# A change to a kernel

A Trainium2 kernel in raw Bass. Each change is traced through the code before it is run; then its result is given, and at the end why.

## The inputs

The reference program's inputs, by name, type and shape:

~~~text
x: float32 [8, 256, 128]
ctx_1024: float32 [8, 256, 128]
mask_Bx1xSxS2_ik1: int32 [8, 1, 256, 256]
mask_1x1xSxS2_ik0: int32 [1, 1, 256, 256]
g_xattn: float32 [4]
g_ffn: float32 [4]
L0_xattn_Wq: float32 [128, 128]
L0_xattn_Wk: float32 [128, 128]
L0_xattn_Wv: float32 [128, 128]
L0_ffn_gate_wi: float32 [128, 512]
L0_ffn_gate_bi: float32 [512]
L0_ffn_gate_wo: float32 [512, 128]
L0_ffn_gate_bo: float32 [128]
L0_ffn_exp_wi: float32 [8, 128, 512]
L0_ffn_exp_bi: float32 [8, 512]
L0_ffn_exp_wo: float32 [8, 512, 128]
L0_ffn_exp_bo: float32 [8, 128]
L1_xattn_adj: float32 [256, 256]
L1_xattn_Wq: float32 [128, 128]
L1_xattn_bq: float32 [128]
L1_xattn_Wk: float32 [128, 128]
L1_xattn_bk: float32 [128]
L1_xattn_Wv: float32 [128, 128]
L1_xattn_bv: float32 [128]
L1_xattn_Wo: float32 [128, 128]
L1_xattn_bo: float32 [128]
L1_ffn_w1: float32 [512, 128]
L1_ffn_b1: float32 [512]
L1_ffn_w2: float32 [128, 512]
L1_ffn_b2: float32 [128]
L2_xattn_wq: float32 [128, 128]
L2_xattn_wk: float32 [128, 128]
L2_xattn_wv: float32 [128, 128]
L2_xattn_wo: float32 [128, 128]
L2_xattn_bo: float32 [128]
L2_ffn_Wg: float32 [8, 128]
L2_ffn_W1: float32 [8, 256, 128]
L2_ffn_b1: float32 [8, 256]
L2_ffn_A1: float32 [8, 16, 128]
L2_ffn_B1: float32 [8, 256, 16]
L2_ffn_W2: float32 [8, 128, 256]
L2_ffn_b2: float32 [8, 128]
L2_ffn_A2: float32 [8, 16, 256]
L2_ffn_B2: float32 [8, 128, 16]
L2_ffn_W3: float32 [8, 256, 128]
L2_ffn_b3: float32 [8, 256]
L2_ffn_A3: float32 [8, 16, 128]
L2_ffn_B3: float32 [8, 256, 16]
L3_xattn_wi: float32 [128, 64]
L3_xattn_Wo: float32 [1024, 128]
L3_xattn_bo: float32 [128]
L3_ffn_Wm: float32 [128, 128]
L3_ffn_bm: float32 [128]
L3_ffn_expert_emb: float32 [16, 16]
L3_ffn_W1: float32 [16, 16, 64]
L3_ffn_b1: float32 [16, 64]
L3_ffn_W2: float32 [16, 64, 16]
L3_ffn_b2: float32 [16, 16]
L3_ffn_Wo: float32 [128, 128]
L3_ffn_bo: float32 [128]
~~~

## The kernel

This version passes the check below. Parts that the changes do not touch are left out, as marked.

~~~python
import math
import concourse.bass as bass
from concourse import mybir
from contextlib import ExitStack
P = 128
BATCH, S, D = 8, 256, 128
NB = 2
TURNS = BATCH // NB
NT = NB * S // P
T = NT * P
H, DH = 16, 8
X_PARTS = (0, 0, 1, 1, 0, 2)
Y_PARTS = (0, 1, 0, 1, 2, 0)
NSEG = len(X_PARTS)
HP = 2
NK = H // HP
NPB = 4
KS = P // HP
KS3 = NSEG * 16
VW = 3 * (DH + 1)
SC = DH ** -0.5
E0, F0 = 8, 512
# ... lines 23 to 25 left out
DK3 = 64
H3, E3, HD3, I3 = 8, 16, 16, 64
NEP = E3 * I3 // P
LAMBDA = 1.0507009873554804934193349852946
ALPHA = 1.6732632423543772848170429916717
EPS = 1e-5
MAGIC = 12582912.0
NEG = -1.0e30
CAP = 1.0e25
class Chain:
    def __init__(self, eng, sem):
        self.eng, self.sem, self.n = eng, sem, 0
    def __call__(self, ins):
        self.n += 1
        ins.then_inc(self.sem, 1)
        self.eng.wait_ge(self.sem, self.n)
def flamingo(nc, A, out, turns=TURNS):
    f32, bf16, i32, u32 = mybir.dt.float32, mybir.dt.bfloat16, mybir.dt.int32, mybir.dt.uint32
    ALU, ACT, AX = mybir.AluOpType, mybir.ActivationFunctionType, mybir.AxisListType
    ctx = ExitStack()
    with ctx:
        def sb(name, shape, dt=f32):
            return ctx.enter_context(nc.sbuf_tensor(name, shape, dt))
        W = {}
# ... lines 50 to 81 left out
        qS = sb("qS", [P, NK, T], bf16)
        kS = sb("kS", [P, NK, T], bf16)
        kf = sb("kf", [P, T])
        vf = sb("vf", [P, NT, D])
# ... lines 86 to 92 left out
        rc = sb("rc", [P, NT, H])
        att = sb("att", [P, NT, D])
        ctxs = att
        attT = sb("attT", [P, T])
        qf = attT
        y = sb("y", [P, NT, D])
        ex = sb("ex", [P, 4, T])
        rl = sb("rl", [P, 4, T])
        f16 = mybir.dt.float16
        pH = ex[:].rearrange("p a k -> p (a k)").bitcast(f16).rearrange("p (n k) -> p n k", n=NPB)
        pL = rl[:].rearrange("p a k -> p (a k)").bitcast(f16).rearrange("p (n k) -> p n k", n=NPB)
        hT = sb("hT", [P, 2, NC0, T])
        pT = hT[:].rearrange("p a c k -> p (a c k)").rearrange("p (n k) -> p n k", n=NPB)
        acc = sb("acc", [P, NT, D])
        mx8 = sb("mx8", [P, 32, 8])
        ix8 = sb("ix8", [P, 32, 8], u32)
        ixf = sb("ixf", [P, 32, 2])
        tw = sb("tw", [P, NT, 2])
        tws = sb("tws", [P, NT])
        oh = sb("oh", [P, 2, NT, 8])
        gw = sb("gw", [P, NT, 8])
        gT = attT[0:8, :]
        lg = y[:].rearrange("p t d -> p (t d)")
        cols = sb("cols", [P, 8, NT])
        hh = rl
        kb = qS[:].rearrange("p j k -> p (j k)")
        qh = kb[:, 0:NT * F0].rearrange("p (t f) -> p t f", t=NT)
        qhT = kb[:, NT * F0:].rearrange("p (t c k) -> p t c k", t=NT, c=NC0)
        oh16 = rl[:, 1:3, :].rearrange("p a (r e) -> p a r e", e=E3)
        gates = sb("gates", [P, 32, E3])
        gb = gates[:].rearrange("p r e -> p (r e)").bitcast(bf16)
        qx = gb[:, 0:T].rearrange("p (t d) -> p t d", t=NT)
        qxT = gb[:, T:2 * T]
        gsum = sb("gsum", [P, 32])
        GT = rl[:, 3, :]
        spread = kS[:].rearrange("p j k -> p (j k)").bitcast(f32).rearrange("p (r d) -> p r d", d=HD3)
        homes = {"hT": hT[:].rearrange("p a c k -> p (a c k)"), "qP": qS[:].rearrange("p j k -> p (j k)").bitcast(f32),
                 "kP": kS[:].rearrange("p j k -> p (j k)").bitcast(f32), "rl": rl[:].rearrange("p a k -> p (a k)"),
                 "m1": m1[:].rearrange("p t k -> p (t k)").bitcast(f32), "ex": ex[:].rearrange("p a k -> p (a k)"),
                 "xn": xn[:].rearrange("p t d -> p (t d)"), "vfree": bfull[:].rearrange("p t k -> p (t k)")}
        for name, (home, at) in SETUP_ONLY.items():
            (rows_, *free), dt = WEIGHTS[name]
            flat = homes[home][0:rows_, at:at + math.prod(free)]
            if dt == "i":
                flat = flat.bitcast(i32)
            W[name] = flat.rearrange("p (a b) -> p a b", a=free[0]) if len(free) > 1 else flat
        ps = ctx.enter_context(nc.psum_tensor("ps", [P, 8, 512], f32))
        def bank(n, width=512):
            return ps[:, n, 0:width]
        sems = {}
        nums = []
        def sem(name):
            if name not in sems:
                sems[name] = ctx.enter_context(nc.semaphore(name))
            return sems[name]
        def upto(name, a, n):
            return sem(name), PER_ATTENTION[name] * (a - (name in PROJECTED)) + n
        turn_end = sem("turn_end")
        GO = {e: sem("go_" + e) for e in ("pe", "act", "dve", "pool")}
        kept = set(sems)
        stored = sem("out_stored")
        block = ctx.enter_context(nc.Block())
        def end_turn(eng, who):
            eng.drain().then_inc(turn_end, 1)
            eng.wait_ge(GO[who], 1)
            eng.sem_clear(GO[who])
        FFN_LN = {0: 1, 1: 3, 2: 5, 3: 7}
        @block.gpsimd
        def _(pool):
            step = Chain(pool, sem("pool_step"))
            pool.memset(mhalf[:], -0.5)
# ... lines 164 to 170 left out
            with pool.Fori(0, turns):
                step = Chain(pool, sem("pool_step"))
                ln = iter(range(8))
                def root(n_ready, n):
                    pool.wait_ge(sem("var_ready"), n_ready)
                    step(pool.tensor_scalar(vare[:], vare[:], EPS, None, ALU.add))
                    pool.tensor_tensor(rstd[:], vare[:], mhalf[:], ALU.pow).then_inc(sem("rstd_ready"), 1)
                def biases():
                    for side, parts, dst, adj in ((0, 2, b1q, W["adj_q"]), (1, 3, b1k, W["adj_k"])):
# ... lines 180 to 187 left out
                        for part in range(parts):
                            last = pool.tensor_copy(dst[:, part], bfull[:])
                            step(last)
                            if part + 1 < parts:
                                step(pool.tensor_tensor(bfull[:], bfull[:], dst[:, part], ALU.subtract))
                    pool.engine_nop().then_inc(sem("l1_bias_ready"), 1)
                def split(src, part):
                    step(pool.tensor_copy(part(0), src))
                    step(pool.tensor_tensor(src, src, part(0), ALU.subtract))
                    step(pool.tensor_copy(part(1), src))
                    return pool.tensor_tensor(part(2), src, part(1), ALU.subtract)
                def keys_values(a):
                    L = f"l{a}_"
                    pool.wait_ge(*upto("kf", a, 1))
                    split(kf[:], lambda n: kp[:, n, :]).then_inc(sem("kp"), 1)
                    pool.wait_ge(*upto("vf", a, 1))
                    split(vf[:].rearrange("p t (h d) -> p (t h) d", h=H),
                          lambda n: vE[:, :, :, n, 0:DH].rearrange("p t h d -> p (t h) d"))\
                        .then_inc(sem("v_ready"), 1)
# ... lines 207 to 217 left out
                pool.wait_ge(*upto("s2", 2, 2 * NK))
                pool.tensor_copy(spread, W["ident"][:].unsqueeze(2).to_broadcast([P, P, HD3])).then_inc(sem("spread"), 1)
                for n in range(8, 11):
                    root(n, n)
                end_turn(pool, "pool")
        @block.tensor
        def _(pe):
# ... lines 225 to 239 left out
            for fc in range(NC0):
                pe.matmul(bank(4, P), W["ones"], W["l0_wo"][:, 0, fc, :], start=fc == 0, stop=fc == NC0 - 1)
            for e in range(E0):
                for fc in range(NC0):
                    last = pe.matmul(ps[0:E0, 5, 0:P], W["pick"][:, e, :], W["l0_wo"][:, e + 1, fc, :],
                                     start=e + fc == 0, stop=e == E0 - 1 and fc == NC0 - 1)
            last.then_inc(sem("colsum"), 1)
            pe.wait_ge(sem("wsum_ready"), 1)
            pe.matmul(bank(6, 2), W["ones"], wsum[:], start=True, stop=True).then_inc(sem("wabs"), 1)
            end_turn(pe, "pe")
            with pe.Fori(0, turns):
# ... lines 251 to 255 left out
                def norm_T(n):
                    pe.wait_ge(sem("xn_ready"), n + 1)
                    for t in range(NT):
                        last = pe.transpose(bank(0)[:, t * P:(t + 1) * P], xn[:, t, :], W["ident"][:])
                    last.then_inc(sem("xT_ps"), 1)
                def keys_values(a):
                    L = f"l{a}_"
                    pe.matmul(bank(6), W[L + "wk"][:], cT[:], start=True, stop=True).then_inc(sem("k_ps"), 1)
                    for t in range(NT):
                        last = pe.matmul(bank(7)[:, t * P:(t + 1) * P], cT[:, t * P:(t + 1) * P], W[L + "wv"][:],
                                         start=True, stop=True)
                    last.then_inc(sem("v_ps"), 1)
                def key_stack(a, j):
                    L = f"l{a}_"
                    if j == 0:
                        pe.wait_ge(*upto("kp", a, 1))
                        pe.wait_ge(*upto("vf", a, 1))
                    if j >= 2:
                        pe.wait_ge(*upto(("ks_act", "ks_dve")[j % 2], a, j // 2))
                    for n in range(3):
                        last = pe.matmul(bank(6 + j % 2), W["sel_y"][:, n, j, :], kp[:, n, :],
                                         start=n == 0, stop=n == 2)
                    last.then_inc(sem("ks_ps"), 1)
                def attention(a):
                    L = f"l{a}_"
# ... lines 281 to 295 left out
                    for u in range(H // 4 * NB):
# ... lines 297 to 302 left out
                        for g in range(4):
                            for n, part in enumerate(bias):
                                pe.matmul(bank(s + g), ident_b[:], part.rearrange("p t k -> p (t k)"), start=n == 0,
                                          stop=False, skip_group_check=True)
                        for qt in range(2):
                            for g in range(4):
                                j, row = 2 * quad + g // 2, 64 * (g % 2)
                                at = b * S + qt * P
                                last = pe.matmul(bank(s + g)[:, qt * S:(qt + 1) * S],
                                                 qS[row:row + KS, j, at:at + P],
                                                 kS[row:row + KS, j, b * S:(b + 1) * S],
                                                 start=not bias, stop=True, skip_group_check=bool(bias))
                        last.then_inc(sem("s1"), 1)
# ... lines 316 to 338 left out
                    for v in range(2 * NK):
# ... lines 340 to 345 left out
                        for hh_ in range(HP):
                            shift = nmT[:, b * S:(b + 1) * S].unsqueeze(1).to_broadcast([P, 2, S])
                            pe.matmul(bank(s + hh_).rearrange("p (t k) -> p t k", t=2),
                                      W["sel_m"][:, HP * j + hh_:HP * j + hh_ + 1].to_broadcast([P, P]), shift,
                                      start=True, stop=False, skip_group_check=True)
                            for part in bias:
                                pe.matmul(bank(s + hh_), ident_b[:], part.rearrange("p t k -> p (t k)"), start=False,
                                          stop=False, skip_group_check=True)
                        for kt in range(2):
                            for hh_ in range(HP):
                                row, at = 64 * hh_, b * S + kt * P
                                last = pe.matmul(bank(s + hh_)[:, kt * S:(kt + 1) * S],
                                                 kS[row:row + KS, j, at:at + P],
                                                 qS[row:row + KS, j, b * S:(b + 1) * S],
                                                 start=False, stop=True, skip_group_check=True)
                        last.then_inc(sem("s2"), 1)
                        if v >= NPB - 1:
# ... lines 363 to 383 left out
                def f0_out(e):
                    pe.wait_ge(sem("f0_h"), NC0 * (e + 1))
                    if e >= 2:
                        pe.wait_ge(sem("f0_out_read"), e - 1)
                    for t in range(NT):
                        for fc in range(NC0):
                            last = pe.matmul(bank(4 + e % 2)[:, t * P:(t + 1) * P],
                                             hT[:, e % 2, fc, t * P:(t + 1) * P], W["l0_wo"][:, e, fc, :],
                                             start=fc == 0, stop=fc == NC0 - 1)
                    last.then_inc(sem("f0_out"), 1)
# ... lines 394 to 449 left out
                def f2_out(e):
                    pe.wait_ge(sem("f2_g"), NH2 * (e + 1))
                    if e >= 2:
                        pe.wait_ge(sem("f2_out_read"), e - 1)
                    for t in range(NT):
                        for hc in range(NH2):
                            last = pe.matmul(bank(4 + e % 2)[:, t * P:(t + 1) * P],
                                             hT[:, e % 2, hc, t * P:(t + 1) * P], W["l2_w2"][:, e, hc, :],
                                             start=hc == 0, stop=hc == NH2 - 1)
                    last.then_inc(sem("f2_out"), 1)
# ... lines 460 to 491 left out
                for t in range(NT):
                    b = t // 2
                    last = pe.matmul(bank(4 + b)[:, (t % 2) * S:(t % 2 + 1) * S], attT[0:DK3, t * P:(t + 1) * P],
                                     GT[0:DK3, b * S:(b + 1) * S], start=True, stop=True)
                last.then_inc(sem("l3_s"), 1)
                pe.wait_ge(sem("l3_p"), 1)
# ... lines 498 to 513 left out
                last.then_inc(sem("l3_o_ps"), 1)
                norm_T(7)
                pe.wait_ge(sem("xT_ready"), n_T(7))
                pe.wait_ge(sem("x_done"), 7)
                pe.matmul(bank(1), W["l3_wm"][:], xT[:], start=True, stop=True).then_inc(sem("f3_h_ps"), 1)
                pe.wait_ge(sem("f3_h"), 1)
                for t in range(NT):
                    last = pe.matmul(bank(3)[:, t * P:(t + 1) * P], qf[:, t * P:(t + 1) * P], W["l3_emb"][:],
                                     start=True, stop=True)
                last.then_inc(sem("f3_lg"), 1)
                pe.wait_ge(sem("f3_hp"), 1)
                for h in range(H3):
                    if h >= 4:
                        pe.wait_ge(sem(("f3_hs_act", "f3_hs_dve")[h % 2]), h // 2 - 1)
                    for n in range(3):
                        last = pe.matmul(ps[0:KS3, 4 + h % 4, :], W["sel_h"][:, n, h, :], qp[:, n, :],
                                         start=n == 0, stop=n == 2)
                    last.then_inc(sem("f3_hs_ps"), 1)
                pe.wait_ge(sem("f3_hs_act"), H3 // 2)
                pe.wait_ge(sem("f3_hs_dve"), H3 // 2)
                def f3_out(n):
                    w, ep = divmod(n, NEP // 2)
                    pe.wait_ge(sem("f3_mid"), n + 1)
                    if ep == 0 and w >= 2:
                        pe.wait_ge(sem("f3_prod"), w - 1)
                    pe.matmul(ps[32 * ep:32 * ep + 32, 4 + w % 2, :], W["l3_w2"][:, n % NEP, :],
                              hT[:, 0, n % 4, :], start=True, stop=True).then_inc(sem("f3_out"), 1)
                def f3_spread(w):
                    if w == 0:
                        pe.wait_ge(sem("f3_gate"), 1)
                        for t in range(NT):
                            last = pe.transpose(bank(6)[:, t * P:(t + 1) * P],
                                                gates[:, 8 * t:8 * t + 8, :].rearrange("p h e -> p (h e)"),
                                                W["ident"][:])
                        last.then_inc(sem("f3_gT_ps"), 1)
                        pe.wait_ge(sem("f3_gT"), 1)
                        pe.wait_ge(sem("spread"), 1)
                    if w >= 2:
                        pe.wait_ge(sem("f3_gr"), w - 1)
                    pe.matmul(bank(6 + w % 2), spread[:, 8 * w:8 * w + 8, :].rearrange("p r d -> p (r d)"), GT, start=True, stop=True).then_inc(sem("f3_gr_ps"), 1)
                    if w == 0:
                        pe.matmul(bank(3), W["l3_b2"][:], GT, start=True, stop=False)
                def f3_sum(w):
                    pe.wait_ge(sem("f3_prod"), w + 1)
                    h = w // 2
                    pe.matmul(bank(3), W["sum_o"][:, P - HD3 * (h + 1):2 * P - HD3 * (h + 1)], ex[:, 2 + w % 2, :],
                              start=False, stop=w == 2 * H3 - 1).then_inc(sem("f3_sum"), 1)
                def f3_step(m):
                    f3_out(m)
                    w, ep = divmod(m, NEP // 2)
                    if ep == NEP // 2 - 1:
                        f3_spread(w)
                        if w >= 1:
                            f3_sum(w - 1)
                for n in range(H3 * NEP):
                    h, ep = divmod(n, NEP)
                    if n >= 3:
                        pe.wait_ge(sem("f3_mid"), n - 2)
                    pe.matmul(bank(n % 3), w1s[:, ep * P:(ep + 1) * P], qS[0:KS3, h, :], start=True, stop=True)\
                      .then_inc(sem("f3_in"), 1)
                    if n >= 2:
                        f3_step(n - 2)
                f3_step(H3 * NEP - 2)
                f3_step(H3 * NEP - 1)
                f3_sum(2 * H3 - 1)
                pe.wait_ge(sem("f3_cT"), 1)
                for t in range(NT):
                    last = pe.matmul(bank(1)[:, t * P:(t + 1) * P], attT[:, t * P:(t + 1) * P], W["l3_fo"][:],
                                     start=True, stop=True)
                last.then_inc(sem("f3_o_ps"), 1)
                end_turn(pe, "pe")
        @block.scalar
        def _(act):
            act.wait_ge(sem("weights_loaded"), 16 * N_WEIGHTS)
            act.activation(tg[:], W["g"][:], ACT.Tanh).then_inc(sem("tg_ready"), 1)
            act.activation(ident_b[:], W["ident"][:], ACT.Copy)
            end_turn(act, "act")
            with act.Fori(0, turns):
                act.wait_ge(sem("cT_ps"), 1)
                act.activation(cT[:], bank(3), ACT.Copy).then_inc(sem("cT_ready"), 1)
                def norm_T(n):
                    act.wait_ge(sem("xT_ps"), n_T(n))
                    act.activation(xT[:], bank(0), ACT.Copy).then_inc(sem("xT_ready"), 1)
                def keys(a):
                    L = f"l{a}_"
                    act.wait_ge(*upto("k_ps", a, 1))
                    if a == 1:
                        ins = act.activation(kf[:], bank(6), ACT.Identity, bias=W["l1_bk"][:])
                    else:
                        ins = act.activation(kf[:], bank(6), ACT.Copy if a else ACT.Relu)
                    ins.then_inc(sem("kf"), 1)
                def key_stack(a, j):
                    L = f"l{a}_"
                    act.wait_ge(*upto("ks_ps", a, j + 1))
                    act.activation(kS[:, j, :], bank(6 + j % 2), ACT.Copy).then_inc(sem("ks_act"), 1)
                def attention(a):
                    L = f"l{a}_"
                    norm_T(LN_OF_ATT[a])
                    act.wait_ge(*upto("q_ps", a, 1))
                    if a == 1:
                        ins = act.activation(qf[:], bank(1), ACT.Identity, bias=q_bias[:], scale=SC)
                    else:
                        ins = act.activation(qf[:], bank(1), ACT.Copy if a else ACT.Relu, scale=SC)
                    ins.then_inc(sem("qf"), 1)
                    for j in range(0, NK, 2):
                        act.wait_ge(*upto("qs_ps", a, j + 1))
                        act.activation(qS[:, j, :], bank(2 + j % 4), ACT.Copy).then_inc(sem("qs_act"), 1)
                    act.wait_ge(*upto("max_T", a, 1))
                    act.activation(nmT[0:2 * H, :], ps[0:2 * H, 0, :].bitcast(bf16)[:, 0:T], ACT.Copy)\
                       .then_inc(sem("nmT"), 1)
                    for v in range(2 * NK):
# ... lines 625 to 633 left out
                    if a:
                        act.wait_ge(*upto("attT_ps", a, 1))
                        act.activation(attT[:], bank(0), ACT.Copy).then_inc(sem("attT"), 1)
                keys(0)
                for j in range(0, NK, 2):
# ... lines 639 to 642 left out
                for n in range(NC0 * (E0 + 1)):
                    act.wait_ge(sem("f0_in"), n + 1)
                    if n >= 4:
                        act.wait_ge(sem("f0_h"), n - 3)
                    act.activation(ex[:, n % 4, :], bank(n % 4), ACT.Exp, bias=l0_exp_bias[:, n:n + 1])
                    act.activation(rl[:, n % 4, :], bank(n % 4), ACT.Relu, bias=W["l0_bi"][:, n:n + 1])\
                       .then_inc(sem("f0_act"), 1)
                    e, fc = divmod(n, NC0)
                    if fc == 0 and e >= 2 and e % 2 == 0:
                        key_stack(1, e - 2)
                act.wait_ge(sem("f0_gT_ps"), 1)
                act.activation(gT, ps[0:8, 7, :], ACT.Copy).then_inc(sem("f0_gT"), 1)
                attention(1)
                keys(2)
                act.wait_ge(sem("f1_qxT_ps"), 1)
                act.activation(qxT, bank(0).bitcast(bf16)[:, 0:T], ACT.Copy).then_inc(sem("f1_qxT"), 1)
                for j in range(0, NK, 2):
                    key_stack(2, j)
# ... lines 661 to 666 left out
                for t in range(NT):
                    act.wait_ge(sem("f1_qhT_ps"), t + 1)
                    act.activation(qhT[:, t].rearrange("p c k -> p (c k)"), bank(1 + t).bitcast(bf16)[:, 0:F0],
                                   ACT.Copy).then_inc(sem("f1_qhT"), 1)
                attention(2)
                norm_T(5)
                act.wait_ge(sem("f2_gap"), 1)
                act.activation(tw[:, :, 1], tws[:], ACT.Exp).then_inc(sem("f2_gap_exp"), 1)
                for n in range(NH2 * E2):
                    act.wait_ge(sem("f2_h1"), n + 1)
                    if n >= 2:
                        act.wait_ge(sem("f2_g"), n - 1)
                    act.activation(ex[:, n % 2, :], bank(2 * (n % 2)), ACT.Silu, bias=W["l2_bias1"][:, n:n + 1]).then_inc(sem("f2_silu"), 1)
                act.wait_ge(sem("f2_gT_ps"), 1)
                act.activation(gT, ps[0:8, 7, :], ACT.Copy).then_inc(sem("f2_gT"), 1)
                act.wait_ge(sem("l3_k_ps"), 1)
                act.activation(GT[0:DK3, :], ps[0:DK3, 1, :], ACT.Copy, scale=DK3 ** -0.5).then_inc(sem("l3_k"), 1)
                norm_T(6)
                act.wait_ge(sem("l3_q_ps"), 1)
                act.activation(attT[0:DK3, :], ps[0:DK3, 3, :], ACT.Copy).then_inc(sem("l3_q"), 1)
                act.wait_ge(sem("l3_max"), 1)
                for t in range(NT):
                    act.activation(ex[:, t // 2, (t % 2) * S:(t % 2 + 1) * S],
                                   bank(4 + t // 2)[:, (t % 2) * S:(t % 2 + 1) * S], ACT.Exp,
                                   bias=cols[:, 0, t:t + 1], accum_out=cols[:, 1, t:t + 1])\
                       .then_inc(sem("l3_exp"), 1)
                act.wait_ge(sem("l3_pT_ps"), 1)
                act.activation(pT[:, 1, 0:T], bank(6), ACT.Copy).then_inc(sem("l3_pT_act"), 1)
                norm_T(7)
                act.wait_ge(sem("f3_h_ps"), 1)
                act.activation(qf[:], bank(1), ACT.Identity, bias=W["l3_bm"][:]).then_inc(sem("f3_h"), 1)
                act.wait_ge(sem("f3_lgm"), 1)
                act.activation(gates[:].rearrange("p h e -> p (h e)"), rl[:, 0, :], ACT.Exp).then_inc(sem("f3_exp"), 1)
                for h in range(0, H3, 2):
                    act.wait_ge(sem("f3_hs_ps"), h + 1)
                    act.activation(qS[0:KS3, h, :], ps[0:KS3, 4 + h % 4, :], ACT.Copy).then_inc(sem("f3_hs_act"), 1)
                def spread(w):
                    if w == 0:
                        act.wait_ge(sem("f3_gT_ps"), 1)
                        act.activation(GT, bank(6), ACT.Copy).then_inc(sem("f3_gT"), 1)
                    act.wait_ge(sem("f3_gr_ps"), w + 1)
                    if w >= 2:
                        act.wait_ge(sem("f3_prod"), w - 1)
                    act.activation(ex[:, w % 2, :], bank(6 + w % 2), ACT.Copy).then_inc(sem("f3_gr"), 1)
                for n in range(H3 * NEP):
                    act.wait_ge(sem("f3_in"), n + 1)
                    if n >= 4:
                        act.wait_ge(sem("f3_out"), n - 3)
                    act.activation(hT[:, 0, n % 4, :], bank(n % 3), ACT.Gelu,
                                   bias=W["l3_b1"][:, n % NEP:n % NEP + 1]).then_inc(sem("f3_mid"), 1)
                    if n >= 5 and (n - 5) % 4 == 0:
                        spread((n - 5) // 4)
                spread(2 * H3 - 1)
                act.wait_ge(sem("f3_sum"), 2 * H3)
                act.activation(attT[:], bank(3), ACT.Copy).then_inc(sem("f3_cT"), 1)
                end_turn(act, "act")
        @block.vector
        def _(dve):
            step = Chain(dve, sem("dve_step"))
            dve.wait_ge(sem("weights_loaded"), 16 * N_WEIGHTS)
            for n, name in enumerate(("l1_w1", "l1_w2")):
                step(dve.tensor_reduce(wsum[:, n:n + 1], W[name], AX.X, ALU.add, apply_absolute_value=True))
            dve.engine_nop().then_inc(sem("wsum_ready"), 1)
            dve.tensor_scalar(l0_exp_bias[:], W["l0_bi"][:], math.log(ALPHA), None, ALU.add)
            dve.tensor_scalar(q_bias[:], W["l1_bq"][:], SC, None, ALU.mult)
            w = W["l3_w1"]
            step(dve.tensor_copy(w1s[:], w))
            step(dve.scalar_tensor_tensor(w, w1s[:], W["less"][0:KS3, 0:1], w, ALU.mult, ALU.add))
            step(dve.tensor_copy(w1s[:], w))
            step(dve.scalar_tensor_tensor(w, w1s[:], W["less"][0:KS3, 1:2], w, ALU.mult, ALU.add))
            dve.tensor_copy(w1s[:], w)
            dve.tensor_reduce(wo3[:], W["l3_wo"].rearrange("p n d -> p d n"), AX.X, ALU.add)
            for m, name in enumerate(("l2_w1", "l2_w3")):
                dve.wait_ge(sem("lora"), m + 1)
                w = W[name][:].rearrange("p e h -> p (e h)")
                dve.tensor_tensor(w, w, ps[:, 4 * m:4 * m + 4, :].rearrange("p n k -> p (n k)"), ALU.add)\
                   .then_inc(sem("merged"), 1)
            dve.wait_ge(sem("lora"), 3)
            w = W["l2_w2"][:].rearrange("p e c d -> p (e c d)")
            dve.tensor_tensor(w, w, ps[:, 0:4, :].rearrange("p n k -> p (n k)"), ALU.add)
            dve.wait_ge(sem("colsum"), 1)
            dve.scalar_tensor_tensor(l0_gate_bo[:], bank(4, P), -LAMBDA * ALPHA, W["l0_gbo"], ALU.mult, ALU.add)
            dve.scalar_tensor_tensor(l0_exp_bo[:], ps[0:E0, 5, 0:P], -LAMBDA * ALPHA, W["l0_ebo"],
                                     ALU.mult, ALU.add)
            dve.wait_ge(sem("wabs"), 1)
            step(dve.tensor_scalar(wmean[:], bank(6, 2), 1.0 / (D * F0), 1e-5, ALU.mult, ALU.max))
            step(dve.reciprocal(wscale[:], wmean[:]))
            for n, (name, dst) in enumerate((("l1_w1", w1q), ("l1_w2", w2q))):
                step(dve.tensor_scalar(W[name], W[name], wscale[:, n:n + 1], -1.0, ALU.mult, ALU.max))
# ... lines 756 to 760 left out
            with dve.Fori(0, turns):
                step = Chain(dve, sem("dve_step"))
                roots = [0]
                def root():
                    roots[0] += 1
                    dve.wait_ge(sem("rstd_ready"), roots[0])
                def layernorm():
# ... lines 768 to 775 left out
                    for t in range(NT):
                        ins = dve.tensor_scalar(xn[:, t, :], x[:, t, :], mv[:, t, 0:1], rstd[:, t:t + 1],
                                                ALU.subtract, ALU.mult)
                    ins.then_inc(sem("xn_ready"), 1)
                def add_projected(banks_, bias, n, gate):
                    step(dve.tensor_tensor(y[:], banks_.rearrange("p (t d) -> p t d", t=NT),
                                           bias[:].unsqueeze(1).to_broadcast([P, NT, D]), ALU.add))
                    dve.scalar_tensor_tensor(x[:], y[:], tg[:, gate:gate + 1], x[:], ALU.mult, ALU.add)\
                       .then_inc(sem("x_done"), 1)
                    dve.wait_ge(sem("x_done"), n)
                def values(a):
                    L = f"l{a}_"
                    dve.wait_ge(*upto("v_ps", a, 1))
                    src = bank(7).rearrange("p (t d) -> p t d", t=NT)
                    if a == 0:
                        ins = dve.tensor_scalar(vf[:], src, 0.0, None, ALU.max)
                    elif a == 1:
                        ins = dve.tensor_tensor(vf[:], src, W["l1_bv"][:].unsqueeze(1).to_broadcast([P, NT, D]), ALU.add)
                    else:
                        ins = dve.tensor_copy(vf[:], src)
                    ins.then_inc(sem("vf"), 1)
                def key_stack(a, j):
                    L = f"l{a}_"
                    dve.wait_ge(*upto("ks_ps", a, j + 1))
                    dve.tensor_copy(kS[:, j, :], bank(6 + j % 2)).then_inc(sem("ks_dve"), 1)
                def split(src):
                    rest = acc[:].rearrange("p t d -> p (t d)")
                    step(dve.tensor_copy(qp[:, 0, :], src))
                    step(dve.tensor_tensor(rest, src, qp[:, 0, :], ALU.subtract))
                    step(dve.tensor_copy(qp[:, 1, :], rest))
                    return dve.tensor_tensor(qp[:, 2, :], rest, qp[:, 1, :], ALU.subtract)
                def attention(a):
                    L = f"l{a}_"
# ... lines 809 to 821 left out
                    step(dve.tensor_scalar(nmp[:, :, 0, :], nm[:], CAP, None, ALU.min))
                    dve.scalar_tensor_tensor(nmp[:, :, 1, :], nm[:], CAP, nmp[:, :, 0, :], ALU.min, ALU.subtract)\
                       .then_inc(sem("max_parts"), 1)
                    for v in range(2 * NK):
# ... lines 826 to 828 left out
                        if not HIGH_BY_ACT(v):
                            step(dve.tensor_copy(pH[:, v % NPB, :], pT[:, v % NPB, :]))
                        dve.tensor_tensor(pL[:, v % NPB, :], pT[:, v % NPB, :], pH[:, v % NPB, :], ALU.subtract)\
                           .then_inc(sem("p_low"), 1)
                    dve.wait_ge(*upto("pv", a, 2 * NK))
# ... lines 834 to 841 left out
                    if a == 0:
# ... lines 843 to 845 left out
                        dve.wait_ge(sem("x_done"), 1)
                    else:
                        ins.then_inc(sem("att_ready"), 1)
                        dve.wait_ge(*upto("o_ps", a, 1))
                        add_projected(bank(1), W[L + "bo"], 2 * a + 1, a)
                def top2(src, n):
                    for r in range(n):
                        ins = dve.max(mx8[:, r, :], src[:, r, :])
                    step(ins)
                    for r in range(n):
                        ins = dve.max_index(ix8[:, r, :], mx8[:, r, :], src[:, r, :])
                    step(ins)
                    step(dve.tensor_copy(ixf[:, 0:n, :], ix8[:, 0:n, 0:2]))
                def expert_weights(done):
                    for k in range(2):
                        dve.tensor_tensor(oh[:, k], W["iota"][:, 0:8].unsqueeze(1).to_broadcast([P, NT, 8]),
                                          ixf[:, 0:NT, k].unsqueeze(2).to_broadcast([P, NT, 8]), ALU.is_equal)\
                           .then_inc(sem("dve_step"), 1)
                    step.n += 2
                    dve.wait_ge(step.sem, step.n)
                    for k in range(2):
                        ins = dve.tensor_tensor(oh[:, k], oh[:, k], tw[:, :, k].unsqueeze(2).to_broadcast([P, NT, 8]),
                                                ALU.mult)
                    step(ins)
                    dve.tensor_tensor(gw[:], oh[:, 0], oh[:, 1], ALU.add).then_inc(sem(done), 1)
                def expert_sum(read, n):
                    for t in range(NT):
                        src = bank(4 + (n[0]) % 2)[:, t * P:(t + 1) * P]
                        if n[1] == 0:
                            ins = dve.tensor_scalar(acc[:, t, :], src, gw[:, t, n[1]:n[1] + 1], None, ALU.mult)
                        else:
                            ins = dve.scalar_tensor_tensor(acc[:, t, :], src, gw[:, t, n[1]:n[1] + 1],
                                                           acc[:, t, :], ALU.mult, ALU.add)
                    ins.then_inc(sem(read), 1)
# ... lines 880 to 903 left out
                for e in range(E0 + 2):
                    if e <= E0:
                        for fc in range(NC0):
                            n = NC0 * e + fc
                            dve.wait_ge(sem("f0_act"), n + 1)
                            if e >= 2 and fc == 0:
                                dve.wait_ge(sem("f0_out"), e - 1)
                            dve.scalar_tensor_tensor(hT[:, e % 2, fc, :], ex[:, n % 4, :], ALPHA, rl[:, n % 4, :],
                                                     ALU.min, ALU.add).then_inc(sem("f0_h"), 1)
                    if e == 1:
# ... lines 914 to 925 left out
                        dve.wait_ge(sem("f0_gate"), 1)
                    if e >= 2 and e % 2 == 1:
                        key_stack(1, e - 2)
                    if e >= 2:
# ... lines 930 to 972 left out
                top2(lgv, NT)
                dve.tensor_tensor(tws[:], mx8[:, 0:NT, 1], mx8[:, 0:NT, 0], ALU.subtract)\
                   .then_inc(sem("f2_gap"), 1)
                dve.wait_ge(sem("f2_gap_exp"), 1)
# ... lines 977 to 981 left out
                for e in range(E2 + 1):
                    if e < E2:
                        for hc in range(NH2):
                            n = NH2 * e + hc
                            dve.wait_ge(sem("f2_silu"), n + 1)
                            dve.wait_ge(sem("f2_h3"), n + 1)
                            if e >= 2 and hc == 0:
                                dve.wait_ge(sem("f2_out"), e - 1)
                            dve.scalar_tensor_tensor(hT[:, e % 2, hc, :], bank(2 * (n % 2) + 1),
                                                     W["l2_bias3"][:, n:n + 1], ex[:, n % 2, :],
                                                     ALU.add, ALU.mult).then_inc(sem("f2_g"), 1)
                    if e >= 1:
# ... lines 994 to 1011 left out
                step(dve.reciprocal(cols[:, 2, :], cols[:, 1, :]))
                for t in range(NT):
                    ins = dve.tensor_scalar(pT[:, 0, t * S:(t + 1) * S], ex[:, t // 2, (t % 2) * S:(t % 2 + 1) * S],
                                            cols[:, 2, t:t + 1], None, ALU.mult)
                ins.then_inc(sem("l3_p"), 1)
                dve.wait_ge(sem("l3_pT_ps"), 2)
                dve.tensor_copy(pT[:, 1, T:2 * T], bank(7)).then_inc(sem("l3_pT_dve"), 1)
                dve.wait_ge(sem("l3_head_ps"), 1)
                dve.tensor_tensor(lg[0:DK3, :], ps[0:DK3, 1, :], attT[0:DK3, :], ALU.add).then_inc(sem("l3_head"), 1)
                dve.wait_ge(sem("l3_o_ps"), 1)
                add_projected(bank(2), W["l3_bo"], 7, 3)
                layernorm()
                dve.wait_ge(sem("f3_lg"), 1)
                step(dve.tensor_copy(lg, bank(3)))
                lgv = lg.rearrange("p (r e) -> p r e", e=E3)
                step(dve.tensor_reduce(gsum[:], lgv, AX.X, ALU.max))
                dve.tensor_tensor(rl[:, 0, :].rearrange("p (r e) -> p r e", e=E3), lgv,
                                  gsum[:].unsqueeze(2).to_broadcast([P, 32, E3]), ALU.subtract)\
                   .then_inc(sem("f3_lgm"), 1)
                split(qf[:]).then_inc(sem("f3_hp"), 1)
                for h in range(1, H3, 2):
                    dve.wait_ge(sem("f3_hs_ps"), h + 1)
                    dve.tensor_copy(qS[0:KS3, h, :], ps[0:KS3, 4 + h % 4, :]).then_inc(sem("f3_hs_dve"), 1)
                top2(lgv, 32)
                for k in range(2):
                    ins = dve.tensor_tensor(oh16[:, k], W["iota"][:].unsqueeze(1).to_broadcast([P, 32, E3]),
                                            ixf[:, :, k:k + 1].to_broadcast([P, 32, E3]), ALU.is_equal)
                step(ins)
                step(dve.tensor_tensor(oh16[:, 0], oh16[:, 0], oh16[:, 1], ALU.add))
                dve.wait_ge(sem("f3_exp"), 1)
                step(dve.tensor_reduce(gsum[:], gates[:], AX.X, ALU.add))
                step(dve.reciprocal(gsum[:], gsum[:]))
                step(dve.tensor_tensor(gates[:], gates[:], oh16[:, 0], ALU.mult))
                dve.tensor_tensor(gates[:], gates[:], gsum[:].unsqueeze(2).to_broadcast([P, 32, E3]), ALU.mult)\
                   .then_inc(sem("f3_gate"), 1)
                for w in range(2 * H3):
                    dve.wait_ge(sem("f3_out"), NEP // 2 * (w + 1))
                    dve.wait_ge(sem("f3_gr"), w + 1)
                    if w >= 2:
                        dve.wait_ge(sem("f3_sum"), w - 1)
                    dve.tensor_tensor(ex[:, 2 + w % 2, :], bank(4 + w % 2), ex[:, w % 2, :], ALU.mult)\
                       .then_inc(sem("f3_prod"), 1)
                dve.wait_ge(sem("f3_o_ps"), 1)
                add_projected(bank(1), W["l3_fbo"], 8, 7)
                end_turn(dve, "dve")
        @block.sync
        def _(sp):
            for name in WEIGHTS:
                w = W[name]
                sp.dma_start(w if name in SETUP_ONLY else w[:], A[name] if WEIGHTS[name][1] != "b" else A[name].bitcast(bf16)).then_inc(
                    sem("weights_loaded"), 16)
            sp.wait_ge(sem("weights_loaded"), 16 * N_WEIGHTS)
            numbers = sorted(s.num for n, s in sems.items() if n not in kept)
            assert numbers[-1] - numbers[0] + 1 == len(numbers)
            def clear():
                sp.wait_ge(turn_end, 4)
                sp.sem_clear(turn_end)
                sp.sem_clear(range(numbers[0], numbers[-1] + 1))
                for e in GO:
                    sp.sem_inc(GO[e], 1)
            xv = A["x"].rearrange("(n p) d -> p n d", p=P)
            cv = A["ctx"].rearrange("(n p) d -> p n d", p=P)
            ov = out.rearrange("(n p) d -> p n d", p=P)
            mq = A["mask1_q"].rearrange("(n p) k -> p n k", p=P)
            mk = A["mask1_k"].rearrange("(n p) k -> p n k", p=P)
            clear()
            with sp.Fori(0, turns) as i:
                sp.dma_start(x[:], xv[:, bass.ds(i * NT, NT), :]).then_inc(sem("x_loaded"), 16)
                sp.dma_start(ctxs[:], cv[:, bass.ds(i * NT, NT), :]).then_inc(sem("ctx_loaded"), 16)
                sp.dma_start(m1[:], mq[:, bass.ds(i * NT, NT), :]).then_inc(sem("masks_loaded"), 16)
                sp.wait_ge(sem("mask_read"), 1)
                sp.wait_ge(sem("masks_loaded"), 16)
                sp.dma_start(m1[:], mk[:, bass.ds(i * NT, NT), :]).then_inc(sem("masks_loaded"), 16)
                sp.wait_ge(sem("x_done"), 8)
                sp.dma_start(ov[:, bass.ds(i * NT, NT), :], x[:]).then_inc(sem("out_stored"), 16)
                sp.wait_ge(sem("out_stored"), 16)
                clear()
def HIGH_BY_ACT(v):
    return v % 2 == 0
PER_ATTENTION = {
# ... lines 1092 to 1098 left out
PROJECTED = ("att_ready", "attT_ps", "attT", "o_ps")
LN_OF_ATT = (0, 2, 4)
def n_T(n):
    return n + 1 - (n > 3)
BF16_ONE = 0x3F80
WEIGHTS = {
    "ident": ([P, P], "f"), "ones": ([P, P], "f"), "pick": ([P, E0, E0], "f"), "iota": ([P, E3], "f"),
    "less": ([P, 2], "f"), "sum_o": ([P, 2 * P - HD3], "f"), "g": ([P, 8], "f"),
    "sel_x": ([P, 3, NK, P], "b"), "sel_y": ([P, 3, NK, P], "b"), "sel_h": ([P, 3, H3, KS3], "b"),
    "sel_m": ([P, H], "b"),
    "l0_wq": ([P, P], "f"), "l0_wk": ([P, P], "f"), "l0_wv": ([P, P], "f"),
# ... lines 1110 to 1127 left out
N_WEIGHTS = len(WEIGHTS)
SETUP_ONLY = {
    "l1_w1": ("m1", 0), "l1_w2": ("m1", F0), "l2_a1": ("hT", 0), "l2_b1": ("hT", E2 * P), "l2_a3": ("hT", E2 * (P + H2)), "l2_b3": ("qP", 0),
    "l3_w1": ("vfree", 0), "l2_a2": ("kP", 0), "l2_b2": ("rl", 0), "l3_wo": ("ex", 0),
    "mask0_q": ("rl", E2 * P), "mask0_k": ("rl", E2 * P + 2 * S),
    "ones": ("xn", 0), "l0_gbo": ("xn", P), "l0_ebo": ("xn", 2 * P), "pick": ("xn", 3 * P),
}
def layout(I):
    import numpy as np
    f = np.float32
    def rows(v):
        return np.repeat(v.reshape(1, -1), P, 0)
    def tiles(m):
        return m.reshape(2, P, -1).transpose(1, 0, 2)
    o = {"ident": np.eye(P, dtype=f), "ones": np.ones((P, P), f),
         "pick": np.repeat(np.eye(E0, dtype=f)[None], P, 0), "iota": rows(np.arange(E3, dtype=f))}
    less = np.zeros((P, 2), f)
# ... lines 1145 to 1147 left out
    o["less"] = less
    o["sum_o"] = np.zeros((P, 2 * P - HD3), f)
    o["sum_o"][:, P - HD3:P] = np.tile(np.eye(HD3, dtype=f), (P // HD3, 1))
    def select(parts, n, width, places, rows_):
        r = np.zeros((P, 3, n, rows_), np.uint16)
        for j in range(n):
            for g, place in enumerate(places):
                for c, part in enumerate(parts):
                    for d in range(width):
                        r[(j * len(places) + g) * width + d, part, j, place + c * width + d] = BF16_ONE
        return r
    o["sel_x"] = select(X_PARTS, NK, DH, (0, 64), P)
    o["sel_y"] = select(Y_PARTS, NK, DH, (0, 64), P)
    o["sel_h"] = select(X_PARTS, H3, HD3, (0,), KS3)
    o["sel_m"] = np.zeros((P, H), np.uint16)
    o["sel_m"][0:2 * H] = np.tile(np.eye(H, dtype=np.uint16) * np.uint16(BF16_ONE), (2, 1))
# ... lines 1164 to 1199 left out
    o["l3_wm"], o["l3_bm"] = I["L3_ffn_Wm"], I["L3_ffn_bm"].reshape(P, 1)
    emb = np.zeros((H3, HD3, H3, E3), f)
    for h in range(H3):
        emb[h, :, h] = I["L3_ffn_expert_emb"]
    o["l3_emb"] = emb.reshape(P, H3 * E3)
    o["l3_w1"] = np.zeros((KS3, E3 * I3), f)
    o["l3_w1"][0:NSEG * HD3] = np.tile(I["L3_ffn_W1"].transpose(1, 0, 2).reshape(HD3, E3 * I3), (NSEG, 1))
    o["l3_b1"] = I["L3_ffn_b1"].reshape(NEP, P).T
    w2 = np.zeros((2, I3, NEP, 2, HD3), f)
    for k in range(2):
        w2[k, :, :, k] = I["L3_ffn_W2"][k::2].transpose(1, 0, 2)
    o["l3_w2"] = w2.reshape(P, NEP, 32)
    b2 = np.zeros((H3, E3, H3, HD3), f)
    for h in range(H3):
        b2[h, :, h] = I["L3_ffn_b2"]
    o["l3_b2"] = b2.reshape(P, P)
# ... lines 1216 to 1218 left out
def kernel(**inputs):
    import numpy as np
    import concourse.bacc as bacc
    from concourse.bass_utils import run_bass_kernel_spmd as run
    nc = bacc.Bacc("TRN2", target_bir_lowering=False, num_devices=1)
    arrays = {k: np.ascontiguousarray(v) for k, v in layout({k: np.asarray(v) for k, v in inputs.items()}).items()}
    A = {k: nc.dram_tensor("in_" + k, v.shape, mybir.dt.from_np(v.dtype), kind="ExternalInput").ap()
         for k, v in arrays.items()}
    out = nc.dram_tensor("out_x", (BATCH * S, D), mybir.dt.float32, kind="ExternalOutput").ap()
    flamingo(nc, A, out)
    r = run(nc, [{"in_" + k: v for k, v in arrays.items()}], core_ids=[0])
    return r.results[0]["out_x"].reshape(BATCH, S, D)
~~~

## The check

Each version is built for the chip and then run in the instruction-level simulator with its race detector on. The run must end, and the outputs must be finite and agree with the reference within bounds. A version can fail by a data race, a semaphore race, a deadlock, NaN or inf, wrong values, a read of memory that it has not written, or a refusal by the build. The simulator fills memory that was never written with NaN and refuses most reads of bytes that still belong to an earlier tile.

## Change 1, to the kernel above

~~~diff
--- before.py
+++ after.py
@@ -125,7 +125,9 @@
         qxT = gb[:, T:2 * T]
         gsum = sb("gsum", [P, 32])
         GT = rl[:, 3, :]
-        spread = kS[:].rearrange("p j k -> p (j k)").bitcast(f32).rearrange("p (r d) -> p r d", d=HD3)
+        kb16 = kS[:].rearrange("p j k -> p (j k)").bitcast(f16)
+        spread = kb16[:, 0:P * HD3].rearrange("p (r d) -> p r d", d=HD3)
+        GTh, GTl = (kb16[:, P * HD3 + n * T:P * HD3 + (n + 1) * T] for n in range(2))
         homes = {"hT": hT[:].rearrange("p a c k -> p (a c k)"), "qP": qS[:].rearrange("p j k -> p (j k)").bitcast(f32),
                  "kP": kS[:].rearrange("p j k -> p (j k)").bitcast(f32), "rl": rl[:].rearrange("p a k -> p (a k)"),
                  "m1": m1[:].rearrange("p t k -> p (t k)").bitcast(f32), "ex": ex[:].rearrange("p a k -> p (a k)"),
@@ -547,24 +549,26 @@
                                                 W["ident"][:])
                         last.then_inc(sem("f3_gT_ps"), 1)
                         pe.wait_ge(sem("f3_gT"), 1)
+                        pe.wait_ge(sem("f3_gT_low"), 1)
                         pe.wait_ge(sem("spread"), 1)
                     if w >= 2:
                         pe.wait_ge(sem("f3_gr"), w - 1)
-                    pe.matmul(bank(6 + w % 2), spread[:, 8 * w:8 * w + 8, :].rearrange("p r d -> p (r d)"), GT, start=True, stop=True).then_inc(sem("f3_gr_ps"), 1)
+                    ones = spread[:, 8 * w:8 * w + 8, :].rearrange("p r d -> p (r d)")
+                    pe.matmul(bank(6 + w % 2), ones, GTh, start=True, stop=False)
+                    pe.matmul(bank(6 + w % 2), ones, GTl, start=False, stop=True).then_inc(sem("f3_gr_ps"), 1)
                     if w == 0:
                         pe.matmul(bank(3), W["l3_b2"][:], GT, start=True, stop=False)
-                def f3_sum(w):
-                    pe.wait_ge(sem("f3_prod"), w + 1)
-                    h = w // 2
-                    pe.matmul(bank(3), W["sum_o"][:, P - HD3 * (h + 1):2 * P - HD3 * (h + 1)], ex[:, 2 + w % 2, :],
-                              start=False, stop=w == 2 * H3 - 1).then_inc(sem("f3_sum"), 1)
+                def f3_sum(h):
+                    pe.wait_ge(sem("f3_head"), h + 1)
+                    pe.matmul(bank(3), W["sum_o"][:, P - HD3 * (h + 1):2 * P - HD3 * (h + 1)], ex[:, 2 + h % 2, :],
+                              start=False, stop=h == H3 - 1).then_inc(sem("f3_sum"), 1)
                 def f3_step(m):
                     f3_out(m)
                     w, ep = divmod(m, NEP // 2)
                     if ep == NEP // 2 - 1:
                         f3_spread(w)
-                        if w >= 1:
-                            f3_sum(w - 1)
+                        if w >= 2 and w % 2 == 0:
+                            f3_sum(w // 2 - 1)
                 for n in range(H3 * NEP):
                     h, ep = divmod(n, NEP)
                     if n >= 3:
@@ -575,7 +579,7 @@
                         f3_step(n - 2)
                 f3_step(H3 * NEP - 2)
                 f3_step(H3 * NEP - 1)
-                f3_sum(2 * H3 - 1)
+                f3_sum(H3 - 1)
                 pe.wait_ge(sem("f3_cT"), 1)
                 for t in range(NT):
                     last = pe.matmul(bank(1)[:, t * P:(t + 1) * P], attT[:, t * P:(t + 1) * P], W["l3_fo"][:],
@@ -703,6 +707,7 @@
                 def spread(w):
                     if w == 0:
                         act.wait_ge(sem("f3_gT_ps"), 1)
+                        act.activation(GTh, bank(6), ACT.Copy).then_inc(sem("f3_gT_high"), 1)
                         act.activation(GT, bank(6), ACT.Copy).then_inc(sem("f3_gT"), 1)
                     act.wait_ge(sem("f3_gr_ps"), w + 1)
                     if w >= 2:
@@ -717,7 +722,7 @@
                     if n >= 5 and (n - 5) % 4 == 0:
                         spread((n - 5) // 4)
                 spread(2 * H3 - 1)
-                act.wait_ge(sem("f3_sum"), 2 * H3)
+                act.wait_ge(sem("f3_sum"), H3)
                 act.activation(attT[:], bank(3), ACT.Copy).then_inc(sem("f3_cT"), 1)
                 end_turn(act, "act")
         @block.vector
@@ -1044,13 +1049,25 @@
                 step(dve.tensor_tensor(gates[:], gates[:], oh16[:, 0], ALU.mult))
                 dve.tensor_tensor(gates[:], gates[:], gsum[:].unsqueeze(2).to_broadcast([P, 32, E3]), ALU.mult)\
                    .then_inc(sem("f3_gate"), 1)
+                dve.wait_ge(sem("f3_gT_high"), 1)
+                dve.tensor_tensor(GTl, bank(6), GTh, ALU.subtract).then_inc(sem("f3_gT_low"), 1)
+                unit = rl[:, 0, :]
                 for w in range(2 * H3):
+                    h = w // 2
                     dve.wait_ge(sem("f3_out"), NEP // 2 * (w + 1))
                     dve.wait_ge(sem("f3_gr"), w + 1)
-                    if w >= 2:
-                        dve.wait_ge(sem("f3_sum"), w - 1)
-                    dve.tensor_tensor(ex[:, 2 + w % 2, :], bank(4 + w % 2), ex[:, w % 2, :], ALU.mult)\
-                       .then_inc(sem("f3_prod"), 1)
+                    if w % 2 == 0:
+                        if h >= 2:
+                            dve.wait_ge(sem("f3_sum"), h - 1)
+                        dve.tensor_tensor(ex[:, 2 + h % 2, :], bank(4), ex[:, 0, :], ALU.mult)\
+                           .then_inc(sem("f3_prod"), 1)
+                    else:
+                        dve.tensor_tensor(unit, bank(5), ex[:, 1, :], ALU.mult).then_inc(sem("f3_prod"), 1)
+                        dve.wait_ge(sem("f3_prod"), w + 1)
+                        dve.tensor_tensor(ex[:, 2 + h % 2, :], ex[:, 2 + h % 2, :], unit, ALU.add)\
+                           .then_inc(sem("f3_head"), 1)
+                        if w + 1 < 2 * H3:
+                            dve.wait_ge(sem("f3_head"), h + 1)
                 dve.wait_ge(sem("f3_o_ps"), 1)
                 add_projected(bank(1), W["l3_fbo"], 8, 7)
                 end_turn(dve, "dve")
~~~

### Trace

1. The hunks, in order.
- Allocation: `spread` becomes an f16 view of `kS`. `GTh` and `GTl` are f16 views behind it.
- PE `f3_spread`: adds a wait on `f3_gT_low`, and two f16 matmuls replace one fp32 matmul into bank 6 or 7.
- PE `f3_sum`: indexed by head, it waits on `f3_head`, reads `ex[:, 2 + h % 2, :]` and accumulates into bank 3. It is called at even w >= 2 and once at the end.
- ACT `spread(0)`: adds a copy bank 6 -> `GTh` with `f3_gT_high`, before the copy bank 6 -> `GT`. The last wait becomes `f3_sum >= H3`.
- DVE: adds `GTl = bank(6) - GTh` with `f3_gT_low`. The products of a pair are added through `unit = rl[:, 0, :]`, with `f3_head`.

2. Does the layout fit? `kS` holds 8 * 512 = 4096 two-byte elements per partition. `spread` takes 128 * 16 = 2048, `GTh` takes 2048..2559 and `GTl` takes 2560..3071. Nothing overlaps, and no SBUF is added. The pool copy still names `spread`, so it converts 0/1 values to f16, exactly.

3. Can `GTh` or `GTl` overwrite keys still in use? ACT writes `GTh` after `act.wait_ge(sem("f3_gT_ps"), 1)`. PE issues that transpose after attention 2's matmuls, and the Trainium skill's TensorE page says matmuls complete in program order. DVE's `GTl` write follows `f3_gT_high`, so it inherits that order. The key stacks were written before those matmuls. The pool writes a disjoint part. This place is clean, as far as printed lines show.

4. Are the new operands legal? The stationary and moving operands are both f16. `bank(6)` is the only PSUM input of the DVE subtract, `GTh` is in SBUF, and the f16 output is in SBUF. The accumulation flags are start then stop on one bank with the same footprint. In the pair, `ones` is 128 columns and the output is 512 fp32, one bank.

5. Does PE read `GTh`, `GTl` and `GT` only when written? It waits for `f3_gT`, which the `GT` copy raises, and `f3_gT_low`, raised by a DVE subtract that itself waited for `f3_gT_high`. All three are covered. Bank 6 is overwritten only after both of its readers have completed, through the same two waits. The b2 matmul still reads the fp32 `GT`.

6. How are those two readers of bank 6 ordered against each other? ACT's lines are:
`act.activation(GTh, bank(6), ACT.Copy).then_inc(sem("f3_gT_high"), 1)`
`act.activation(GT, bank(6), ACT.Copy).then_inc(sem("f3_gT"), 1)`
DVE's are:
`dve.wait_ge(sem("f3_gT_high"), 1)`
`dve.tensor_tensor(GTl, bank(6), GTh, ALU.subtract)`
The semaphore reaches 1 when the first copy completes. That releases DVE just as ACT starts its second copy of the same 512 columns on all 128 partitions. DVE does not wait for `f3_gT`, and ACT does not wait for `f3_gT_low`.

7. Could anything else separate them? DVE has finished the gates, because ACT's `f3_gT_ps` depends on `f3_gate`, so DVE is already parked at its wait. ACT has no wait between its copies. The overlap is therefore the usual schedule, once per turn. The Trainium skill's PSUM page states that ScalarE and VectorE accessing one bank and quadrant at once raises `PSUM_COLLISION`, read against read included, and that colliding reads mostly return wrong data. The elsewhere printed splits give the engines distinct banks: 6 for ACT and 7 for DVE in `l3_pT`, and even and odd banks in `f2`. This is an unordered bank conflict.

8. Does the pair sum run without a stall? For w = 0, `f3_out` 4 and `f3_gr` 1 give `f3_prod` 1. For w = 1, `f3_out` 8 and `f3_gr` 2 give `f3_prod` 2, and the add gives `f3_head` 1. PE reaches `f3_sum(0)` at m = 11, with 12 outs issued. The needed `f3_gr` 2 comes from ACT `spread(1)` after gelu 9, whose inputs are already issued. For w = 4, DVE waits for `f3_sum` 1, issued at w = 2. For w = 14, it waits for `f3_sum` 6, issued as `f3_sum(5)` at w = 12. `f3_sum(6)` comes at w = 14 and `f3_sum(7)` after the loop: eight increments, matching ACT's `H3`, and `stop=h == H3 - 1` closes the group.

9. Are buffers reused safely in the pair sum? The add waits for `f3_prod >= w + 1`, so both products have landed. The following `f3_head` wait protects `unit` and orders the next write. `ex[:, 2 + h % 2]` is rewritten at h >= 2 only after `f3_sum >= h - 1`, meaning head h - 2 was read. For banks 4 and 5, PE's `f3_prod >= w - 1` still covers product w - 2, and the same count covers `ex[:, w % 2]` on ACT. These semaphores each have one incrementing engine.

10. Is `unit` free? `rl[:, 0]` was read by ACT's Exp, and DVE waited for `f3_exp`. `oh16` uses rows 1 and 2, and `GT` row 3. There is no overlap.

11. Are values preserved? Gates lie in 0..1. High plus low f16 leaves an absolute error near 2^-25, and the 0/1 matrix copies them. Adding the halves before `sum_o` sums the same eight-row groups. Numerically this is fine.

12. The three new semaphores are created by name, and the contiguity assert covers them. The total cannot be formed from printed lines.

13. Weighing: deadlock, stale reads and arithmetic all close. What remains is the ACT/DVE read pair on bank 6 in step 6, which no wait orders and which overlaps on the natural schedule. The only doubt is whether the detector counts two reads of one bank; the check names PSUM bank conflicts as races. The forecast is a bank conflict at the `GT` copy and the `GTl` subtract.

Verdict before the run: it fails with a data race (chance of passing: 30 in 100).

### Result

The version failed with a data race.

~~~text
PsumBankConflict: PSUM bank conflict (core 0): DVE READ(ps) and the earlier Activation READ(ps) both use PSUM bank 6, partitions 0-31, and nothing orders them: the earlier instruction is Activation instruction #242 and engine DVE is only synchronized with Activation instructions through #241.
Prior Instruction I-3537 : ACT Activation out=[dt.float32@rl_set+1536:[[2048, 128], [1, 512]]] in=[dt.float32@ps_set+3072:[[4096, 128], [1, 512]], 0, 1, 0] func=ActivationFunctionType.Copy  update:S[f3_gT]++1
Current Instruction I-4800 : DVE TensorTensor wait:S[f3_gT_high]>=1 out=[dt.float16@kS_set+2560:[[4096, 128], [1, 512]]] in=[dt.float32@ps_set+3072:[[4096, 128], [1, 512]], dt.float16@kS_set+2048:[[4096, 128], [1, 512]]] op=AluOpType.subtract  update:S[f3_gT_low]++1
~~~

## Trying a fix

Step 6 found it: Activation #242 is the `GT` copy that raises `f3_gT`, while DVE, released by `f3_gT_high`, is synchronized only through #241, the `GTh` copy. Both read bank 6. DVE must also wait for `f3_gT`, which reverses no printed order.

~~~diff
--- before.py
+++ after.py
@@ -1051,4 +1051,5 @@
                    .then_inc(sem("f3_gate"), 1)
                 dve.wait_ge(sem("f3_gT_high"), 1)
+                dve.wait_ge(sem("f3_gT"), 1)
                 dve.tensor_tensor(GTl, bank(6), GTh, ALU.subtract).then_inc(sem("f3_gT_low"), 1)
                 unit = rl[:, 0, :]
~~~

The subtract now starts after both Activation reads of bank 6, and PE still waits for `f3_gT_low` before overwriting it. Activation raises `f3_gT` before any wait that depends on DVE's subtract, so no cycle forms, and no semaphore is added. Banks 4 and 5 keep their `f3_prod` guards, and the head counts close at eight. What remains is a fault the first stop hid in the pair sum, or the f16 accuracy; both look unlikely. Chance of passing: 89 in 100.

The patched version passed the check.

The run confirms that one more wait orders both Activation reads of bank 6 before DVE's subtract; the patched version was not run on a chip. It cures the fault and keeps the whole change. It gives up only the overlap of the `GT` copy with the subtract, which is the conflict itself. The run also bears out the head sums and the f16 accuracy within the check's bounds.

## Why change 1 failed

The deciding rule is in the message and in the Trainium skill's PSUM page: two engines on one bank and quadrant must be ordered, reads included. In the kernel before the change, only ACT read bank 6 at this point, so there were no reads by two engines to order.

On a chip the fault would do harm if the reads overlap: that page reports `PSUM_COLLISION` and mostly wrong data for colliding reads. This version was not run on a chip.

The trace in hindsight. Step 6 decided it: it names the very pair of reads in the message and shows that DVE waits only for `f3_gT_high`. Step 11 has a slip: "an absolute error near 2^-25". A gate just below 1 leaves a residual up to 2^-12, whose f16 half-step is 2^-24, so the bound is 2^-24; that has no bearing on the result. Step 8's counts hold when redone (NEP // 2 = 4, m = 11, eight sums). Step 13 says that the check names PSUM bank conflicts as races, but the check as printed names a data race and a semaphore race, not bank conflicts. Step 13's doubt whether two reads count is settled by the message. The patched version keeps the pair sum and the f16 layout, which supports steps 2, 8, 9 and 10 in the simulator. Step 3 leans partly on left-out attention lines, as it says.

To carry over. When a change adds a second engine's access to a PSUM bank, check that every access of the other engine to that bank and quadrant, reads included, is ordered before it or after it. A wait on the other engine's compute instruction that produces its other operand orders, of that engine's compute, only that instruction and those before it.
